# Macaron layer: expert feed-forward, low-rank-key attention, expert feed-forward, pipelined over batches

A Trainium2 kernel in raw Bass, and a series of changes to it. Each change is traced through the code, then its result is given.

The kernel runs three stages per batch: A and C are gated expert feed-forwards, and B is attention with a softmax that subtracts the row maximum. `turn_steps` lays the steps of several batches into 32 slots per turn, and every engine walks that same list, with the middle turns in a `Fori` loop. X has four SBUF slots, indexed by batch modulo 4; PE results go through a three-bank PSUM ring for VectorE, another three-bank ring for ScalarE, and two accumulation banks. Semaphore counts worked out in advance by `At.count` order producers against consumers across engines and DMAs. DMAs issued from the sync engine load X, stack the query and key halves into `qs` and `ks`, and store the result.

## The inputs

The reference program's inputs, by name, type and shape:

~~~text
L0_attn_x: float32 [16, 512, 128]
L0_attn_Wq: float32 [256, 128]
L0_attn_Wkv_down: float32 [64, 128]
L0_attn_Wk_up: float32 [256, 64]
L0_attn_Wv_up: float32 [256, 64]
L0_attn_Wo: float32 [128, 256]
L0_ffn_gate_w: float32 [8, 128]
L0_ffn_gate_b: float32 [8]
L0_ffn_w1: float32 [8, 128, 256]
L0_ffn_b1: float32 [8, 256]
L0_ffn_w2: float32 [8, 256, 128]
L0_ffn_b2: float32 [8, 128]
~~~

## The kernel

This version passes the check below.

~~~python
from contextlib import ExitStack
import concourse.bass as bass
from concourse import mybir
from concourse.alu_op_type import AluOpType as ALU
F32 = mybir.dt.float32
F32R = mybir.dt.float32r
I32 = mybir.dt.int32
ACT = mybir.ActivationFunctionType
AX = mybir.AxisListType
P = 128
EPS = 1e-5
RSQRT_MAGIC = 0x5F3759DF
NEWTON_STEPS = 3
EXPERTS, UNITS = 8, 16
TILES, HEADS, GROUP = 4, 8, 4
GROUPS = HEADS // GROUP
LAG = 3
def turn_steps(t, batches):
    slots = [[] for _ in range(2 * UNITS)]
    def put(slot, stage, batch, name, k=0):
        if 0 <= batch < batches:
            slots[slot].append((stage, batch, name, k))
    for half, stage, b in ((0, "A", t), (UNITS, "C", t - 2)):
        for u in range(UNITS):
            if u % 2 == 0 and u // 2 + 1 < EXPERTS:
                put(half + u, stage, b, "gb", u // 2 + 1)
            put(half + u, stage, b, "h", u)
            if u >= LAG:
                put(half + u, stage, b, "y", u - LAG)
    for half, stage, b in ((UNITS, "A", t), (0, "C", t - 3)):
        for i in range(LAG):
            put(half + i, stage, b, "y", UNITS - LAG + i)
        put(half + LAG - 1, stage, b, "fix")
        put(half + 5, stage, b, "back")
    put(6, "C", t - 3, "store")
    put(UNITS + 5, "A", t + 1, "load")
    b = t - 1
    for n in range(2):
        put(2 + n, "B", b, "v", n)
    for n in range(HEADS * TILES):
        put(n // 2, "B", b, "max", n)
    put(10, "B", b, "mrow", 0)
    put(UNITS + 2, "B", b, "mrow", 1)
    for n in range(HEADS * TILES):
        put(UNITS + n // 2, "B", b, "s", n)
    late = [(3, "pv", 0), (5, "pv", 1), (7, "pv", 2), (9, "pv", 3), (12, "sum", 0), (13, "pv", 4), (14, "pv", 5),
            (15, "pv", 6), (17, "pv", 7), (21, "sum", 1), (23, "wo", 0), (24, "back", 0)]
    for g, start in enumerate((5, 15)):
        for kt in range(1, TILES):
            late += [(start + 2 * (kt - 1) + j // 2, "add", (g * TILES + kt) * GROUP + j) for j in range(GROUP)]
    for at, name, k in late:
        if at < UNITS:
            put(UNITS + at, "B", b, name, k)
        else:
            put(at - UNITS, "B", b - 1, name, k)
    for at, stage, b in ((8, "C", t - 2), (UNITS + 8, "A", t + 1)):
        put(at, stage, b, "norm")
        put(at + 2, stage, b, "xT")
        put(at + 4, stage, b, "logits")
        put(at + 6, stage, b, "gT")
        put(at + 7, stage, b, "gb", 0)
    put(UNITS + 6, "B", t, "norm")
    put(UNITS + 8, "B", t, "xT")
    for g, at in enumerate((9, 13)):
        put(UNITS + at, "B", t, "q", g)
        put(UNITS + at + 1, "B", t, "k", g)
    return [step for slot in slots for step in slot]
def start_steps():
    return [("A", 0, n, 0) for n in ("load", "norm", "xT", "logits", "gT", "gb")]
ADDS = {
    "d_full": {"xT": 1, "logits": 2, "gT": 1, "h": 1, "back": 1, "q": 1, "k": 1, "max": 1, "mrow": 1, "sum": 1},
    "a_full": {"gb": 1, "v": 1, "s": 1, "wo": 1},
    "xn_done": {"norm": 1},
    "lg_done": {"logits": 1},
    "ex_done": {"logits": 1},
    "g_done": {"logits": 1},
    "hh_done": {"h": 1},
    "hl_done": {"h": 1},
    "y_used": {"y": 1},
    "y_full": {"fix": 1},
    "yT_done": {"fix": 1},
    "q_stacked": {"q": 16 * 3 * GROUP},
    "k_stacked": {"k": 16 * 3 * GROUP},
    "m_stacked": {"mrow": 32},
    "p_used": {"pv": 1},
    "p_added": {"add": 1},
    "o_read": {"sum": 1},
    "o_done": {"sum": 1},
    "x_in": {"load": 16},
    "x_out": {"store": 16},
}
ADDS["d_done"] = ADDS["d_full"]
ADDS["a_done"] = ADDS["a_full"]
def macaron_kernel(nc, x, wq, wkv_down, wk_up, wv_up, wo, gate_w, gate_b, w1, b1, w2, b2, out):
    BATCHES, TOKENS, D = x.shape
    HID = w1.shape[2]
    RANK = wkv_down.shape[0]
    HD = wq.shape[0]
    DH = HD // HEADS
    SCALE = float(DH) ** -0.5
    assert D == P and TOKENS == TILES * P and HID == 2 * P and HD == GROUPS * P and w1.shape[0] == EXPERTS
    STACK = 3 * DH
    KROWS = STACK + 2
    GROWS = 72
    D_RING, A_RING, X_RING = 3, 3, 4
    H_RING, GB_RING, P_RING = 4, 4, TILES
    FIRST_LOOPED, LAST_LOOPED = 3, BATCHES - 2
    LOOPS = LAST_LOOPED - FIRST_LOOPED + 1
    turns = [turn_steps(t, BATCHES) for t in range(BATCHES + 3)]
    before = start_steps() + [st for t in range(FIRST_LOOPED) for st in turns[t]]
    body = turns[FIRST_LOOPED]
    after = [st for t in range(LAST_LOOPED + 1, BATCHES + 3) for st in turns[t]]
    per_body = {sem: sum(adds.get(st[2], 0) for st in body) for sem, adds in ADDS.items()}
    assert per_body["d_full"] % D_RING == 0 and per_body["a_full"] % A_RING == 0
    counts = {}
    for sem, adds in ADDS.items():
        n = 0
        for st in start_steps() + [st for steps in turns for st in steps]:
            n += adds.get(st[2], 0)
            if st[2] in adds:
                counts[sem, st] = n
    with ExitStack() as ctx:
        def sb(name, shape, dt=F32):
            return ctx.enter_context(nc.sbuf_tensor(name, shape, dt))
        def sem(name):
            return ctx.enter_context(nc.semaphore(name))
        X = sb("X", [P, X_RING, TILES, D])
        w1h, w1l = sb("w1h", [P, EXPERTS * HID], F32R), sb("w1l", [P, EXPERTS * HID], F32R)
        w2h, w2l = sb("w2h", [P, UNITS, D], F32R), sb("w2l", [P, UNITS, D], F32R)
        wqkv_h, wqkv_l = sb("wqkv_h", [P, 3, HD], F32R), sb("wqkv_l", [P, 3, HD], F32R)
        wo_h, wo_l = sb("wo_h", [P, GROUPS, D], F32R), sb("wo_l", [P, GROUPS, D], F32R)
        gw_h, gw_l = sb("gw_h", [P, EXPERTS], F32R), sb("gw_l", [P, EXPERTS], F32R)
        neg_b1 = sb("neg_b1", [P, UNITS])
        b1_masked = sb("b1_masked", [P, UNITS, EXPERTS])
        gate_bias = sb("gate_bias", [P, TILES, EXPERTS])
        first_wins = sb("first_wins", [P, TILES, EXPERTS])
        b2_sb = sb("b2_sb", [EXPERTS, D])
        corr_f = sb("corr_f", [EXPERTS, D])
        corr = sb("corr", [GROWS, D], F32R)
        pick = sb("pick", [GROWS, EXPERTS, P], F32R)
        ident = sb("ident", [P, P])
        ones = sb("ones", [P, DH])
        stats, mv = sb("stats", [P, TILES, 6]), sb("mv", [P, TILES, 2])
        veps, rstd, nt = sb("veps", [P, TILES]), sb("rstd", [P, TILES]), sb("nt", [P, TILES])
        half_bits = sb("half_bits", [P, TILES], I32)
        xn = {s: sb("xn" + s, [P, TILES, D]) for s in "ABC"}
        xT_h = {s: sb("xT_h" + s, [P, TOKENS], F32R) for s in "ABC"}
        xT_l = {s: sb("xT_l" + s, [P, TOKENS], F32R) for s in "ABC"}
        lg, ex, pr = (sb(n, [P, TILES, EXPERTS]) for n in ("lg", "ex", "pr"))
        eq, cand, one1, one2, pr2, G = (sb(n, [P, TILES, EXPERTS]) for n in ("eq", "cand", "one1", "one2", "pr2", "G"))
        mx, sm, rs, m1, s1, m2, s2 = (sb(n, [P, TILES]) for n in ("mx", "sm", "rs", "m1", "s1", "m2", "s2"))
        gT = {s: sb("gT" + s, [GROWS, TOKENS], F32R) for s in "AC"}
        gb = sb("gb", [P, GB_RING, TOKENS])
        hg = sb("hg", [P, H_RING, TOKENS])
        hh, hl = sb("hh", [P, H_RING, TOKENS], F32R), sb("hl", [P, H_RING, TOKENS], F32R)
        yT, yT_B = sb("yT", [P, TOKENS]), sb("yT_B", [P, TOKENS])
        nat_h, nat_l = sb("nat_h", [P, 2, TOKENS], F32R), sb("nat_l", [P, 2, TOKENS], F32R)
        qs, ks = sb("qs", [KROWS, HEADS, TOKENS], F32R), sb("ks", [KROWS, HEADS, TOKENS], F32R)
        V = sb("V", [P, TILES, HD])
        neg_m = sb("neg_m", [P, TILES, HEADS])
        mrow_h, mrow_l = sb("mrow_h", [GROUP, TOKENS], F32R), sb("mrow_l", [GROUP, TOKENS], F32R)
        probs = sb("probs", [P, P_RING, GROUP, TOKENS])
        rden, o_n = sb("rden", [P, TOKENS]), sb("o_n", [P, TOKENS])
        o_h, o_l = sb("o_h", [P, GROUPS, TOKENS], F32R), sb("o_l", [P, GROUPS, TOKENS], F32R)
        pick_f = hg[0:GROWS, 0:2, :].rearrange("p a n -> p (a n)").rearrange("p (e n) -> p e n", e=EXPERTS)
        up_T = hg[0:RANK, 2, :]
        w1_raw = probs[:, 0, :, :].rearrange("p a n -> p (a n)")
        w2_raw = probs[:, 1, :, :].rearrange("p a n -> p (a n)").rearrange("p (u d) -> p u d", u=UNITS)
        wq_raw = probs[:, 2, 0, 0:GROUPS * D].rearrange("p (g d) -> p g d", g=GROUPS)
        wo_raw = probs[:, 2, 0, 256:256 + HD]
        wk_raw = probs[:, 2, 1, 0:GROUPS * RANK].rearrange("p (g r) -> p g r", g=GROUPS)
        wv_raw = probs[:, 2, 1, 128:128 + GROUPS * RANK].rearrange("p (g r) -> p g r", g=GROUPS)
        down_raw = probs[0:RANK, 2, 1, 256:256 + D]
        gw_raw = probs[0:EXPERTS, 2, 2, 0:D]
        b1_raw = probs[0:UNITS, 2, 2, 128:128 + P]
        dve_ring = [ctx.enter_context(nc.psum_tensor(f"dve_ring{i}", [P, TOKENS], F32)) for i in range(D_RING)]
        act_ring = [ctx.enter_context(nc.psum_tensor(f"act_ring{i}", [P, TOKENS], F32)) for i in range(A_RING)]
        y_bank = ctx.enter_context(nc.psum_tensor("y_bank", [P, TOKENS], F32))
        o_bank = ctx.enter_context(nc.psum_tensor("o_bank", [P, TOKENS], F32))
        S = {name: sem(name) for name in ADDS}
        d_full, d_done, a_full, a_done = S["d_full"], S["d_done"], S["a_full"], S["a_done"]
        weights_in = sem("weights_in")
        consts_made = sem("consts_made")
        setup_pe = sem("setup_pe")
        setup_dve = sem("setup_dve")
        link = sem("link")
        pool_link = sem("pool_link")
        class At:
            def __init__(self, step, turn):
                self.stage, _, self.name, self.k = self.step = step
                self.turn = turn
                self.batch = step[1] if turn is None else turn + step[1]
            def count(self, name, step=None, k=None, back=0, batch=0, stage=None):
                def key(turn):
                    return (name, (stage or self.stage, self.step[1] + batch + turn, step or self.name,
                                   self.k if k is None else k))
                if self.turn is None:
                    return counts.get(key(0), 0) - back
                n = counts[key(0)] - back
                assert all(counts[key(i)] - back == n + i * per_body[name] for i in range(LOOPS)), (name, self.step)
                return n + self.turn * per_body[name]
            def bank(self, name, ring):
                return (counts[name, self.step] - ADDS[name][self.name]) % ring
        def wait(eng, semaphore, value):
            if isinstance(value, int) and value <= 0:
                return
            eng.wait_ge(semaphore, value)
        def walk(eng, does):
            for step in before:
                if step[2] in does:
                    does[step[2]](At(step, None))
            with eng.Fori(0, LOOPS) as turn:
                for step in body:
                    if step[2] in does:
                        does[step[2]](At(step, turn))
            for step in after:
                if step[2] in does:
                    does[step[2]](At(step, None))
        print("SBUF left", nc.sbuf_bytes_remaining)
        block = ctx.enter_context(nc.Block())
        @block.sync
        def _(sp):
            x_v = x.rearrange("b (p n) d -> b p n d", n=TILES)
            out_v = out.rearrange("b (p n) d -> b p n d", n=TILES)
            for dst, src in (
                (wq_raw, wq.rearrange("(g p) d -> p g d", p=P)), (wo_raw, wo),
                (wk_raw, wk_up.rearrange("(g p) r -> p g r", p=P)),
                (wv_raw, wv_up.rearrange("(g p) r -> p g r", p=P)),
                (down_raw, wkv_down), (gw_raw, gate_w),
                (b1_raw, b1.rearrange("e (h p) -> (e h) p", p=P)),
                (w2_raw, w2.rearrange("e (h p) d -> p (e h) d", p=P)),
                (w1_raw.rearrange("p (e h) -> p e h", e=EXPERTS), w1.rearrange("e p h -> p e h")),
                (b2_sb[:], b2),
            ) + tuple((gate_bias[:, n, :], gate_b.partition_broadcast(P)) for n in range(TILES)):
                sp.dma_start(dst, src).then_inc(weights_in, 16)
            def load(at):
                wait(sp, S["x_in"], at.count("x_in", back=16))
                wait(sp, S["x_out"], at.count("x_out", "store", stage="C", batch=-X_RING))
                sp.dma_start(X[:, at.batch % X_RING, :, :], x_v[at.batch]).then_inc(S["x_in"], 16)
            def qk(at):
                sp.wait_ge(d_done, at.count("d_done"))
                wait(sp, a_full, at.count("a_full", "s", (at.k + 1) * GROUP * TILES - 1, batch=-1))
                kind, g = "qk".index(at.name), at.k
                stack = (qs, ks)[kind]
                halves = ((nat_h, nat_h, nat_l), (nat_h, nat_l, nat_h))[kind]
                for j in range(GROUP):
                    for r, half in enumerate(halves):
                        sp.dma_start(stack[r * DH:(r + 1) * DH, g * GROUP + j, :].bitcast(F32),
                                     half[j * DH:(j + 1) * DH, kind, :].bitcast(F32)).then_inc(S[at.name + "_stacked"], 16)
            def mrow(at):
                sp.wait_ge(d_done, at.count("d_done"))
                for r, row in enumerate((mrow_h, mrow_l)):
                    sp.dma_start(qs[STACK + r:STACK + r + 1, at.k * GROUP:(at.k + 1) * GROUP, :].rearrange("p h n -> p (h n)")
                                 .bitcast(F32), row[:].bitcast(F32)).then_inc(S["m_stacked"], 16)
            def store(at):
                sp.wait_ge(d_done, at.count("d_done", "back", 0))
                sp.dma_start(out_v[at.batch], X[:, at.batch % X_RING, :, :]).then_inc(S["x_out"], 16)
            walk(sp, {"load": load, "q": qk, "k": qk, "mrow": mrow, "store": store})
            sp.wait_ge(S["x_out"], 16 * BATCHES)
        WEIGHT_DMAS = 10 + TILES
        @block.gpsimd
        def _(pool):
            pool.memset(ident[:], 0.0).then_inc(pool_link, 1)
            pool.memset(pick_f, 0.0).then_inc(pool_link, 1)
            pool.memset(ones[:], 1.0)
            for e in range(EXPERTS):
                pool.memset(first_wins[:, :, e:e + 1], float(EXPERTS - e))
            pool.wait_ge(pool_link, 2)
            pool.affine_select(out=ident[:], in_=ident[:], compare_op=ALU.not_equal, fill=1.0, base=0,
                               pattern=[[-1, P]], channel_multiplier=1)
            pool.affine_select(out=pick_f, in_=pick_f, compare_op=ALU.not_equal, fill=1.0, base=0,
                               pattern=[[-1, EXPERTS], [0, P]], channel_multiplier=1).then_inc(pool_link, 1)
            pool.wait_ge(pool_link, 3)
            pool.affine_select(out=pick_f, in_=pick_f, compare_op=ALU.not_equal, fill=1.0, base=-64,
                               pattern=[[-1, EXPERTS], [0, P]], channel_multiplier=1).then_inc(consts_made, 1)
            def h(at):
                slot = at.k % H_RING
                pool.wait_ge(S["hh_done"], at.count("hh_done"))
                pool.tensor_tensor(hl[:, slot, :], hg[:, slot, :], hh[:, slot, :].bitcast(F32),
                                   ALU.subtract).then_inc(S["hl_done"], 1)
            def add(at):
                m, j = divmod(at.k, GROUP)
                kt = m % TILES
                pool.wait_ge(S["p_used"], at.count("p_used", "pv", m))
                if kt > 1:
                    pool.wait_ge(S["p_added"], at.count("p_added", "add", at.k - GROUP))
                pool.tensor_tensor(probs[:, kt, j, :], probs[:, kt - 1, j, :], probs[:, kt, j, :],
                                   ALU.add).then_inc(S["p_added"], 1)
            walk(pool, {"h": h, "add": add})
        @block.scalar
        def _(act):
            def logits(at):
                act.wait_ge(S["lg_done"], at.count("lg_done"))
                act.activation(ex[:], lg[:], ACT.Exp).then_inc(S["ex_done"], 1)
            def gb_(at):
                act.wait_ge(a_full, at.count("a_full"))
                act.activation(gb[:, at.k % GB_RING, :], act_ring[at.bank("a_full", A_RING)][:],
                               ACT.Copy).then_inc(a_done, 1)
            def h(at):
                slot = at.k % H_RING
                act.wait_ge(d_done, at.count("d_done"))
                wait(act, S["y_used"], at.count("y_used", "y", at.k, back=H_RING))
                act.activation(hh[:, slot, :], hg[:, slot, :], ACT.Copy).then_inc(S["hh_done"], 1)
            def fix(at):
                act.wait_ge(S["y_full"], at.count("y_full"))
                act.activation(yT[:], y_bank[:], ACT.Copy).then_inc(S["yT_done"], 1)
            def v(at):
                act.wait_ge(a_full, at.count("a_full"))
                act.activation(V[:, 2 * at.k:2 * at.k + 2, :].rearrange("p n d -> p (n d)"),
                               act_ring[at.bank("a_full", A_RING)][:], ACT.Copy).then_inc(a_done, 1)
            def s_(at):
                m, j = divmod(at.k, GROUP)
                g, kt = divmod(m, TILES)
                act.wait_ge(a_full, at.count("a_full"))
                if j == 0:
                    last_group = {"k": GROUPS - 1, "batch": -1} if g == 0 else {"k": g - 1}
                    if kt < TILES - 1:
                        last_group["k"] = (last_group["k"] * TILES + kt + 2) * GROUP - 1
                        wait(act, S["p_added"], at.count("p_added", "add", **last_group))
                    else:
                        wait(act, d_full, at.count("d_full", "sum", **last_group))
                act.activation(probs[:, m % P_RING, j, :], act_ring[at.bank("a_full", A_RING)][:],
                               ACT.Exp, scale=SCALE).then_inc(a_done, 1)
            def wo_(at):
                act.wait_ge(a_full, at.count("a_full"))
                act.activation(yT_B[:], act_ring[at.bank("a_full", A_RING)][:], ACT.Copy).then_inc(a_done, 1)
            act.wait_ge(weights_in, 16 * WEIGHT_DMAS)
            walk(act, {"logits": logits, "gb": gb_, "h": h, "fix": fix, "v": v, "s": s_, "wo": wo_})
        @block.vector
        def _(dve):
            V_ = nc.vector
            steps_linked = {"norm": 5 + 3 * NEWTON_STEPS, "logits": 16, "gT": 1, "xT": 1, "mrow": 1, "sum": 1, "q": 1, "k": 1}
            per_turn = sum(steps_linked.get(st[2], 0) for st in body)
            linked = {"n": 0, "turn": None}
            def chain(ins):
                linked["n"] += 1
                ins.then_inc(link, 1)
                n, turn = linked["n"], linked["turn"]
                dve.wait_ge(link, n if turn is None else n + turn * per_turn)
            def split_done(hi, lo, src):
                chain(V_.tensor_copy(hi, src))
                return V_.tensor_tensor(lo, src, hi.bitcast(F32), ALU.subtract)
            V_.memset(corr[:].bitcast(F32), 0.0)
            for s in "AC":
                V_.memset(gT[s][:].bitcast(F32), 0.0)
            V_.memset(b1_masked[:], 0.0)
            V_.memset(ks[STACK:KROWS, :, :].bitcast(F32), 1.0)
            dve.wait_ge(weights_in, 16 * WEIGHT_DMAS)
            split_done(w1h[:], w1l[:], w1_raw)
            split_done(w2h[:], w2l[:], w2_raw)
            dve.wait_ge(consts_made, 1)
            V_.tensor_copy(pick[:], pick_f)
            dve.wait_ge(setup_pe, 1)
            split_done(wqkv_h[:, 0, :], wqkv_l[:, 0, :], dve_ring[0][:, 0:HD])
            split_done(wo_h[:].rearrange("p g d -> p (g d)"), wo_l[:].rearrange("p g d -> p (g d)"),
                       dve_ring[0][:, HD:HD + GROUPS * D])
            V_.tensor_copy(up_T, dve_ring[1][0:RANK, :])
            split_done(gw_h[:], gw_l[:], dve_ring[2][:, 0:EXPERTS])
            for e in range(EXPERTS):
                V_.tensor_copy(b1_masked[:, 2 * e:2 * e + 2, e], dve_ring[2][:, EXPERTS + 2 * e:EXPERTS + 2 * e + 2])
            V_.tensor_scalar(neg_b1[:], dve_ring[2][:, EXPERTS:EXPERTS + UNITS], -1.0, None,
                             ALU.mult).then_inc(setup_dve, 1)
            dve.wait_ge(setup_pe, 2)
            split_done(wqkv_h[:, 1:3, :].rearrange("p a n -> p (a n)"),
                       wqkv_l[:, 1:3, :].rearrange("p a n -> p (a n)"), act_ring[0][:])
            chain(V_.tensor_tensor(corr_f[:], act_ring[1][0:EXPERTS, 0:D], b2_sb[:], ALU.add))
            chain(V_.tensor_copy(corr[0:EXPERTS, :], corr_f[:]))
            V_.tensor_copy(corr[64:64 + EXPERTS, :], corr[0:EXPERTS, :])
            V_.tensor_tensor(corr[32:32 + EXPERTS, :], corr_f[:], corr[0:EXPERTS, :].bitcast(F32),
                             ALU.subtract).then_inc(setup_dve, 1)
            def norm(at):
                xb = X[:, at.batch % X_RING, :, :]
                if at.stage == "A":
                    dve.wait_ge(S["x_in"], at.batch * 16 + 16)
                else:
                    dve.wait_ge(d_done, at.count("d_done", "back", stage="AB"["BC".index(at.stage)]))
                for n in range(TILES):
                    last = V_.bn_stats(out=stats[:, n, :], in_=xb[:, n, :])
                chain(last)
                V_.memset(nt[:, 0:1], 0.0)
                for n in range(TILES):
                    last = V_.bn_aggr(mv[:, n, :], stats[:, n, :])
                chain(last)
                chain(V_.tensor_scalar(veps[:], mv[:, :, 1], EPS, None, ALU.add))
                chain(V_.tensor_scalar(half_bits[:], veps[:].bitcast(I32), 1, None, ALU.logical_shift_right))
                last = V_.tensor_scalar(rstd[:].bitcast(I32), half_bits[:], -1.0, float(RSQRT_MAGIC), ALU.mult, ALU.add)
                for _ in range(NEWTON_STEPS):
                    chain(last)
                    chain(V_.tensor_tensor(nt[:], rstd[:], rstd[:], ALU.mult))
                    chain(V_.scalar_tensor_tensor(out=nt[:], in0=nt[:], scalar=-0.5, in1=veps[:], op0=ALU.mult, op1=ALU.mult))
                    last = V_.scalar_tensor_tensor(out=rstd[:], in0=nt[:], scalar=1.5, in1=rstd[:], op0=ALU.add, op1=ALU.mult)
                chain(last)
                for n in range(TILES):
                    last = V_.tensor_scalar(xn[at.stage][:, n, :], xb[:, n, :], mv[:, n, 0:1], rstd[:, n:n + 1],
                                            ALU.subtract, ALU.mult)
                last.then_inc(S["xn_done"], 1)
            def ring(at):
                dve.wait_ge(d_full, at.count("d_full"))
                return dve_ring[at.bank("d_full", D_RING)]
            def xT(at):
                split_done(xT_h[at.stage][:], xT_l[at.stage][:], ring(at)[:]).then_inc(d_done, 1)
            def wide(small):
                return small.unsqueeze(2).to_broadcast([P, TILES, EXPERTS])
            def logits(at):
                bank = ring(at)
                V_.tensor_tensor(lg[:], bank[:, 0:TILES * EXPERTS].rearrange("p (n e) -> p n e", n=TILES),
                                 gate_bias[:], ALU.add).then_inc(d_done, 2)
                dve.wait_ge(d_done, at.count("d_done"))
                chain(V_.tensor_reduce(mx[:], lg[:], AX.X, ALU.max))
                V_.tensor_tensor(lg[:], lg[:], wide(mx[:]), ALU.subtract).then_inc(S["lg_done"], 1)
                dve.wait_ge(S["ex_done"], at.count("ex_done"))
                chain(V_.tensor_reduce(sm[:], ex[:], AX.X, ALU.add))
                chain(V_.reciprocal(rs[:], sm[:]))
                chain(V_.tensor_tensor(pr[:], ex[:], wide(rs[:]), ALU.mult))
                chain(V_.tensor_reduce(m1[:], pr[:], AX.X, ALU.max))
                chain(V_.tensor_tensor(eq[:], pr[:], wide(m1[:]), ALU.is_equal))
                chain(V_.tensor_tensor(cand[:], eq[:], first_wins[:], ALU.mult))
                chain(V_.tensor_reduce(s1[:], cand[:], AX.X, ALU.max))
                chain(V_.tensor_tensor(one1[:], cand[:], wide(s1[:]), ALU.is_equal))
                chain(V_.scalar_tensor_tensor(out=pr2[:], in0=one1[:], scalar=-2.0, in1=pr[:], op0=ALU.mult, op1=ALU.add))
                chain(V_.tensor_reduce(m2[:], pr2[:], AX.X, ALU.max))
                chain(V_.tensor_tensor(eq[:], pr2[:], wide(m2[:]), ALU.is_equal))
                chain(V_.tensor_tensor(cand[:], eq[:], first_wins[:], ALU.mult))
                chain(V_.tensor_reduce(s2[:], cand[:], AX.X, ALU.max))
                chain(V_.tensor_tensor(one2[:], cand[:], wide(s2[:]), ALU.is_equal))
                chain(V_.tensor_tensor(one2[:], one2[:], one1[:], ALU.add))
                V_.scalar_tensor_tensor(out=G[:], in0=pr[:], scalar=0.5, in1=one2[:], op0=ALU.mult,
                                        op1=ALU.mult).then_inc(S["g_done"], 1)
            def gT_(at):
                bank = ring(at)
                rows = gT[at.stage]
                chain(V_.tensor_copy(rows[0:EXPERTS, :], bank[0:EXPERTS, :]))
                V_.tensor_copy(rows[32:32 + EXPERTS, :], rows[0:EXPERTS, :])
                V_.tensor_tensor(rows[64:64 + EXPERTS, :], bank[0:EXPERTS, :], rows[0:EXPERTS, :].bitcast(F32),
                                 ALU.subtract).then_inc(d_done, 1)
            def h(at):
                wait(dve, S["hl_done"], at.count("hl_done", back=H_RING))
                if at.k % 2 == 0:
                    dve.wait_ge(a_done, at.count("a_done", "gb", at.k // 2))
                V_.scalar_tensor_tensor(out=hg[:, at.k % H_RING, :], in0=ring(at)[:], scalar=neg_b1[:, at.k:at.k + 1],
                                        in1=gb[:, (at.k // 2) % GB_RING, :], op0=ALU.max, op1=ALU.mult).then_inc(d_done, 1)
            def back(at):
                xb = X[:, at.batch % X_RING, :, :].rearrange("p n d -> p (n d)")
                V_.tensor_tensor(xb, ring(at)[:], xb, ALU.add).then_inc(d_done, 1)
            def qk(at):
                slot, stacked = "qk".index(at.name), at.name + "_stacked"
                wait(dve, S[stacked], at.count(stacked, back=ADDS[stacked][at.name]))
                split_done(nat_h[:, slot, :], nat_l[:, slot, :], ring(at)[:]).then_inc(d_done, 1)
            def max_(at):
                head, n = divmod(at.k, TILES)
                V_.tensor_reduce(neg_m[:, n, head:head + 1], ring(at)[:], AX.X, ALU.max, negate=True).then_inc(d_done, 1)
            def mrow(at):
                bank = ring(at)
                wait(dve, S["m_stacked"], at.count("m_stacked", back=32))
                split_done(mrow_h[:], mrow_l[:], bank[0:GROUP, :]).then_inc(d_done, 1)
            def sum_(at):
                g = at.k
                V_.reciprocal(rden[:], ring(at)[:]).then_inc(d_done, 1)
                dve.wait_ge(d_done, at.count("d_done"))
                V_.tensor_tensor(o_n[:], o_bank[:], rden[:], ALU.mult).then_inc(S["o_read"], 1)
                dve.wait_ge(S["o_read"], at.count("o_read", "sum", g))
                chain(V_.tensor_copy(o_h[:, g, :], o_n[:]))
                V_.tensor_tensor(o_l[:, g, :], o_n[:], o_h[:, g, :].bitcast(F32), ALU.subtract).then_inc(S["o_done"], 1)
            does = {"norm": norm, "xT": xT, "logits": logits, "gT": gT_, "h": h, "back": back, "q": qk, "k": qk,
                    "max": max_, "mrow": mrow, "sum": sum_}
            for step in before:
                if step[2] in does:
                    does[step[2]](At(step, None))
            with dve.Fori(0, LOOPS) as turn:
                linked["turn"], start = turn, linked["n"]
                for step in body:
                    if step[2] in does:
                        does[step[2]](At(step, turn))
                assert linked["n"] - start == per_turn
            linked["n"] += (LOOPS - 1) * per_turn
            linked["turn"] = None
            for step in after:
                if step[2] in does:
                    does[step[2]](At(step, None))
        @block.tensor
        def _(pe):
            def product3(dst, wh, wl, mh, ml, start=True, stop=True):
                pe_mm(dst, wh, mh, start=start, stop=False)
                pe_mm(dst, wl, mh, start=False, stop=False)
                return pe_mm(dst, wh, ml, start=False, stop=stop)
            def pe_mm(dst, w, m, start=True, stop=True):
                return nc.tensor.matmul(dst, w, m, start=start, stop=stop)
            pe.wait_ge(weights_in, 16 * WEIGHT_DMAS)
            pe.wait_ge(consts_made, 1)
            for g in range(GROUPS):
                nc.tensor.transpose(dve_ring[0][:, g * P:(g + 1) * P], wq_raw[:, g, :], ident[:])
                nc.tensor.transpose(dve_ring[0][:, HD + g * D:HD + (g + 1) * D], wo_raw[:, g * P:(g + 1) * P], ident[:])
                nc.tensor.transpose(dve_ring[1][0:RANK, g * P:(g + 1) * P], wk_raw[:, g, :], ident[:])
                nc.tensor.transpose(dve_ring[1][0:RANK, HD + g * P:HD + (g + 1) * P], wv_raw[:, g, :], ident[:])
            nc.tensor.transpose(dve_ring[2][:, 0:EXPERTS], gw_raw, ident[0:EXPERTS, 0:EXPERTS])
            nc.tensor.transpose(dve_ring[2][:, EXPERTS:EXPERTS + UNITS], b1_raw,
                                ident[0:UNITS, 0:UNITS]).then_inc(setup_pe, 1)
            pe.wait_ge(setup_dve, 1)
            pe_mm(act_ring[0][:], down_raw, up_T)
            for u in range(UNITS):
                last = pe_mm(act_ring[1][0:EXPERTS, 0:D], b1_masked[:, u, :], w2_raw[:, u, :],
                             start=(u == 0), stop=(u == UNITS - 1))
            last.then_inc(setup_pe, 1)
            pe.wait_ge(setup_dve, 2)
            def ring_d(at):
                wait(pe, d_done, at.count("d_done", back=D_RING + ADDS["d_full"][at.name] - 1))
                return dve_ring[at.bank("d_full", D_RING)]
            def ring_a(at):
                wait(pe, a_done, at.count("a_done", back=A_RING))
                return act_ring[at.bank("a_full", A_RING)]
            def tokens(n):
                return slice(n * P, (n + 1) * P)
            def xT(at):
                bank = ring_d(at)
                pe.wait_ge(S["xn_done"], at.count("xn_done", "norm", 0))
                for n in range(TILES):
                    last = nc.tensor.transpose(bank[:, tokens(n)], xn[at.stage][:, n, :], ident[:])
                last.then_inc(d_full, 1)
            def logits(at):
                bank = ring_d(at)
                pe.wait_ge(d_done, at.count("d_done", "xT", 0))
                for n in range(TILES):
                    last = product3(bank[:, n * EXPERTS:(n + 1) * EXPERTS], xT_h[at.stage][:, tokens(n)], xT_l[at.stage][:, tokens(n)],
                                    gw_h[:], gw_l[:])
                last.then_inc(d_full, 2)
            def gT_(at):
                bank = ring_d(at)
                pe.wait_ge(S["g_done"], at.count("g_done", "logits", 0))
                for n in range(TILES):
                    last = nc.tensor.transpose(bank[0:EXPERTS, tokens(n)], G[:, n, :], ident[:])
                last.then_inc(d_full, 1)
            def gb_(at):
                bank = ring_a(at)
                if at.k == 0:
                    pe.wait_ge(d_done, at.count("d_done", "gT", 0))
                pe_mm(bank[:], pick[:, at.k, :], gT[at.stage][:]).then_inc(a_full, 1)
            def h(at):
                product3(ring_d(at)[:], w1h[:, at.k * P:(at.k + 1) * P], w1l[:, at.k * P:(at.k + 1) * P],
                         xT_h[at.stage][:], xT_l[at.stage][:]).then_inc(d_full, 1)
            def y(at):
                slot = at.k % H_RING
                pe.wait_ge(S["hl_done"], at.count("hl_done", "h"))
                if at.k == 0:
                    wait(pe, S["yT_done"], at.count("yT_done", "fix", 0, back=1))
                product3(y_bank[:], w2h[:, at.k, :], w2l[:, at.k, :], hh[:, slot, :], hl[:, slot, :],
                         start=at.k == 0, stop=False).then_inc(S["y_used"], 1)
            def fix(at):
                pe_mm(y_bank[:], corr[:], gT[at.stage][:], start=False, stop=True).then_inc(S["y_full"], 1)
            def back(at):
                bank = ring_d(at)
                if at.stage == "B":
                    pe.wait_ge(a_done, at.count("a_done", "wo", 0))
                else:
                    pe.wait_ge(S["yT_done"], at.count("yT_done", "fix", 0))
                for n in range(TILES):
                    last = nc.tensor.transpose(bank[:, tokens(n)], (yT_B if at.stage == "B" else yT)[:, tokens(n)], ident[:])
                last.then_inc(d_full, 1)
            def qk(at):
                bank, kind, g = ring_d(at), "qk".index(at.name), at.k
                if at.k == 0:
                    pe.wait_ge(d_done, at.count("d_done", "xT", 0))
                product3(bank[:], wqkv_h[:, kind, g * P:(g + 1) * P], wqkv_l[:, kind, g * P:(g + 1) * P],
                         xT_h[at.stage][:], xT_l[at.stage][:]).then_inc(d_full, 1)
            def v(at):
                bank = ring_a(at)
                for i in range(2):
                    n = 2 * at.k + i
                    last = product3(bank[:, i * HD:(i + 1) * HD], xT_h[at.stage][:, tokens(n)], xT_l[at.stage][:, tokens(n)],
                                    wqkv_h[:, 2, :], wqkv_l[:, 2, :])
                last.then_inc(a_full, 1)
            def max_(at):
                head, n = divmod(at.k, TILES)
                bank = ring_d(at)
                if at.k % (GROUP * TILES) == 0:
                    pe.wait_ge(S["q_stacked"], at.count("q_stacked", "q", head // GROUP))
                    pe.wait_ge(S["k_stacked"], at.count("k_stacked", "k", head // GROUP))
                pe_mm(bank[:], qs[0:STACK, head, tokens(n)], ks[0:STACK, head, :]).then_inc(d_full, 1)
            def mrow(at):
                bank = ring_d(at)
                pe.wait_ge(d_done, at.count("d_done", "max", (at.k + 1) * GROUP * TILES - 1))
                for n in range(TILES):
                    last = nc.tensor.transpose(bank[0:GROUP, tokens(n)], neg_m[:, n, at.k * GROUP:(at.k + 1) * GROUP],
                                               ident[:])
                last.then_inc(d_full, 1)
            def s_(at):
                m, j = divmod(at.k, GROUP)
                g, kt = divmod(m, TILES)
                bank = ring_a(at)
                if kt == 0 and j == 0:
                    pe.wait_ge(S["m_stacked"], at.count("m_stacked", "mrow", g))
                head = g * GROUP + j
                pe_mm(bank[:], ks[:, head, tokens(kt)], qs[:, head, :]).then_inc(a_full, 1)
            def pv(at):
                g, kt = divmod(at.k, TILES)
                pe.wait_ge(a_done, at.count("a_done", "s", at.k * GROUP + GROUP - 1))
                if kt == 0:
                    wait(pe, S["o_read"], at.count("o_read", "sum", g, back=1))
                for j in range(GROUP):
                    head = g * GROUP + j
                    last = nc.tensor.matmul(o_bank[j * DH:(j + 1) * DH, :], V[:, kt, head * DH:(head + 1) * DH],
                                            probs[:, at.k % P_RING, j, :], start=kt == 0, stop=kt == TILES - 1)
                last.then_inc(S["p_used"], 1)
            def sum_(at):
                bank = ring_d(at)
                pe.wait_ge(S["p_added"], at.count("p_added", "add", (at.k + 1) * TILES * GROUP - 1))
                for j in range(GROUP):
                    last = nc.tensor.matmul(bank[j * DH:(j + 1) * DH, :], ones[:], probs[:, TILES - 1, j, :], start=True, stop=True)
                last.then_inc(d_full, 1)
            def wo_(at):
                bank = ring_a(at)
                pe.wait_ge(S["o_done"], at.count("o_done", "sum", GROUPS - 1))
                for g in range(GROUPS):
                    last = product3(bank[:], wo_h[:, g, :], wo_l[:, g, :], o_h[:, g, :], o_l[:, g, :],
                                    start=g == 0, stop=g == GROUPS - 1)
                last.then_inc(a_full, 1)
            walk(pe, {"xT": xT, "logits": logits, "gT": gT_, "gb": gb_, "h": h, "y": y, "fix": fix, "back": back,
                      "q": qk, "k": qk, "v": v, "max": max_, "mrow": mrow, "s": s_, "pv": pv, "sum": sum_, "wo": wo_})
_INS = ['L0_attn_x', 'L0_attn_Wq', 'L0_attn_Wkv_down', 'L0_attn_Wk_up', 'L0_attn_Wv_up', 'L0_attn_Wo',
        'L0_ffn_gate_w', 'L0_ffn_gate_b', 'L0_ffn_w1', 'L0_ffn_b1', 'L0_ffn_w2', 'L0_ffn_b2']
def kernel(**inputs):
    import numpy as _np
    import concourse.bacc as _bacc
    from concourse import mybir as _mybir
    from concourse.bass_utils import run_bass_kernel_spmd as _run
    nc = _bacc.Bacc("TRN2", target_bir_lowering=False, num_devices=1)
    arrays, args = {}, []
    for name in _INS:
        a = _np.ascontiguousarray(inputs[name])
        arrays[f"in_{name}_dram"] = a
        args.append(nc.dram_tensor(f"in_{name}_dram", a.shape, _mybir.dt.from_np(a.dtype), kind="ExternalInput").ap())
    shape = inputs['L0_attn_x'].shape
    args.append(nc.dram_tensor("out_0_dram", shape, _mybir.dt.float32, kind="ExternalOutput").ap())
    macaron_kernel(nc, *args)
    r = _run(nc, [arrays], core_ids=[0])
    return r.results[0]["out_0_dram"]
~~~

## The check

Each version is built for the chip and then run in the instruction-level simulator with its race detector on. The run must end, and the outputs must be finite and agree with the reference within bounds. A version can fail by a data race (a PSUM bank conflict among them), a semaphore race, a deadlock, NaN or inf, wrong values, a read of memory that it has not written, or a refusal by the build. The simulator fills memory that was never written with NaN and refuses most reads of bytes that still belong to an earlier tile.

## Change 1, to the kernel above

~~~diff
--- before.py
+++ after.py
@@ -61,9 +61,10 @@
         put(at + 7, stage, b, "gb", 0)
     put(UNITS + 6, "B", t, "norm")
     put(UNITS + 8, "B", t, "xT")
-    for g, at in enumerate((9, 13)):
-        put(UNITS + at, "B", t, "q", g)
-        put(UNITS + at + 1, "B", t, "k", g)
+    put(UNITS + 9, "B", t, "q", 0)
+    put(UNITS + 10, "B", t, "k", 0)
+    put(UNITS + 15, "B", t, "q", 1)
+    put(0, "B", t - 1, "k", 1)
     return [step for slot in slots for step in slot]
 def start_steps():
     return [("A", 0, n, 0) for n in ("load", "norm", "xT", "logits", "gT", "gb")]
@@ -201,6 +202,8 @@
                 return n + self.turn * per_body[name]
             def bank(self, name, ring):
                 return (counts[name, self.step] - ADDS[name][self.name]) % ring
+        def x_place(eng, at):
+            return at.batch % X_RING if at.turn is None else eng.snap(at.batch % X_RING)
         def wait(eng, semaphore, value):
             if isinstance(value, int) and value <= 0:
                 return
@@ -216,7 +219,6 @@
             for step in after:
                 if step[2] in does:
                     does[step[2]](At(step, None))
-        print("SBUF left", nc.sbuf_bytes_remaining)
         block = ctx.enter_context(nc.Block())
         @block.sync
         def _(sp):
@@ -234,12 +236,13 @@
             ) + tuple((gate_bias[:, n, :], gate_b.partition_broadcast(P)) for n in range(TILES)):
                 sp.dma_start(dst, src).then_inc(weights_in, 16)
             def load(at):
-                wait(sp, S["x_in"], at.count("x_in", back=16))
+                place = x_place(sp, at)
+                if at.turn is None:
+                    wait(sp, S["xn_done"], at.count("xn_done", "norm", batch=-1))
                 wait(sp, S["x_out"], at.count("x_out", "store", stage="C", batch=-X_RING))
-                sp.dma_start(X[:, at.batch % X_RING, :, :], x_v[at.batch]).then_inc(S["x_in"], 16)
+                sp.dma_start(X[:, place, :, :], x_v[at.batch]).then_inc(S["x_in"], 16)
             def qk(at):
                 sp.wait_ge(d_done, at.count("d_done"))
-                wait(sp, a_full, at.count("a_full", "s", (at.k + 1) * GROUP * TILES - 1, batch=-1))
                 kind, g = "qk".index(at.name), at.k
                 stack = (qs, ks)[kind]
                 halves = ((nat_h, nat_h, nat_l), (nat_h, nat_l, nat_h))[kind]
@@ -253,8 +256,9 @@
                     sp.dma_start(qs[STACK + r:STACK + r + 1, at.k * GROUP:(at.k + 1) * GROUP, :].rearrange("p h n -> p (h n)")
                                  .bitcast(F32), row[:].bitcast(F32)).then_inc(S["m_stacked"], 16)
             def store(at):
+                place = x_place(sp, at)
                 sp.wait_ge(d_done, at.count("d_done", "back", 0))
-                sp.dma_start(out_v[at.batch], X[:, at.batch % X_RING, :, :]).then_inc(S["x_out"], 16)
+                sp.dma_start(out_v[at.batch], X[:, place, :, :]).then_inc(S["x_out"], 16)
             walk(sp, {"load": load, "q": qk, "k": qk, "mrow": mrow, "store": store})
             sp.wait_ge(S["x_out"], 16 * BATCHES)
         WEIGHT_DMAS = 10 + TILES
@@ -374,6 +378,7 @@
                     dve.wait_ge(S["x_in"], at.batch * 16 + 16)
                 else:
                     dve.wait_ge(d_done, at.count("d_done", "back", stage="AB"["BC".index(at.stage)]))
+                V_.memset(nt[:, 0:1], 0.0)
                 for n in range(TILES):
                     last = V_.bn_stats(out=stats[:, n, :], in_=xb[:, n, :])
                 chain(last)
@@ -440,7 +445,7 @@
                 V_.scalar_tensor_tensor(out=hg[:, at.k % H_RING, :], in0=ring(at)[:], scalar=neg_b1[:, at.k:at.k + 1],
                                         in1=gb[:, (at.k // 2) % GB_RING, :], op0=ALU.max, op1=ALU.mult).then_inc(d_done, 1)
             def back(at):
-                xb = X[:, at.batch % X_RING, :, :].rearrange("p n d -> p (n d)")
+                xb = X[:, x_place(dve, at), :, :].rearrange("p n d -> p (n d)")
                 V_.tensor_tensor(xb, ring(at)[:], xb, ALU.add).then_inc(d_done, 1)
             def qk(at):
                 slot, stacked = "qk".index(at.name), at.name + "_stacked"
~~~

The change moves group 1's `q` and `k` steps later, removes `qk`'s `a_full` wait, limits `load`'s ordering on earlier loads to an `xn_done` wait outside the loop, snaps some `X` indices, and adds a memset. Two things are to be checked: whether every `s` read of `qs` and `ks` precedes their overwriting DMAs, and whether each load lands before the next can increment `x_in`.

In slot 31 of turn t, `s` 30 and 31 of batch t-1 are put before `put(UNITS + 15, "B", t, "q", 1)`, and `k` 1 follows in slot 0 of the next turn. `q` 0 and `k` 0 stand in slots 25 and 26, after `s` 15 in slot 23. SP's `qk` waits on its own step's `d_done`, which DVE raises only after that step's `d_full` from PE. The Trainium skill's page "TensorE: Matmul & The Clock Gate" has matmuls start and complete in program order, so each group's 16 `s` reads end before its DMAs.

Loads 1, 2 and 3 lie outside the loop. Load b waits on `xn_done` of stage A's norm b-1, which itself waited for `x_in` to reach 16b.

In the loop, load t+1 waits on the store of t-3, which waits on stage C's `back` in slot 5. On DVE's in-order queue, stage A's norm of t came earlier, in slot 24 of turn t-1, so load t has landed. The added memset writes `nt`, which Newton's first `tensor_tensor` overwrites before any read.

Verdict: it passes the check.

Result: the version passed the check.

## Change 2, on top of change 1

~~~diff
--- before.py
+++ after.py
@@ -61,10 +61,9 @@
         put(at + 7, stage, b, "gb", 0)
     put(UNITS + 6, "B", t, "norm")
     put(UNITS + 8, "B", t, "xT")
-    put(UNITS + 9, "B", t, "q", 0)
-    put(UNITS + 10, "B", t, "k", 0)
-    put(UNITS + 15, "B", t, "q", 1)
-    put(0, "B", t - 1, "k", 1)
+    for g, at in enumerate((9, 13)):
+        put(UNITS + at, "B", t, "q", g)
+        put(UNITS + at + 1, "B", t, "k", g)
     return [step for slot in slots for step in slot]
 def start_steps():
     return [("A", 0, n, 0) for n in ("load", "norm", "xT", "logits", "gT", "gb")]
@@ -373,7 +372,7 @@
             V_.tensor_tensor(corr[32:32 + EXPERTS, :], corr_f[:], corr[0:EXPERTS, :].bitcast(F32),
                              ALU.subtract).then_inc(setup_dve, 1)
             def norm(at):
-                xb = X[:, at.batch % X_RING, :, :]
+                xb = X[:, x_place(dve, at), :, :]
                 if at.stage == "A":
                     dve.wait_ge(S["x_in"], at.batch * 16 + 16)
                 else:
~~~

The change puts group 1's `q` and `k` steps at slots `UNITS + 13` and `UNITS + 14`, and makes `norm` index `X` through `x_place`. Two things are to be checked: whether `norm` reads the `X` slot that `load` and `back` wrote for its batch, and whether the previous batch's `s` matmuls finish reading `qs` and `ks` before `qk`'s DMAs overwrite them.

In the loop body `norm` runs for stages C, B and A with batches turn+1, turn+3 and turn+4, and `x_place` snaps each modulo 4. Stage B's `back` writes batch turn+1, stage A's `back` batch turn+3, and `load` fills batch turn+4. The waits on `d_done` and `x_in` still stand before `bn_stats`, so `norm` reads the right slot, complete.

`s` n of batch t-1 sits in slot 16 + n // 2, so `s` 28 and 29 are in slot 30, and 30 and 31 in slot 31. `q` 1 of batch t is now in slot 29, so PE issues its matmuls before these four. SP's `qk` waits only on that step's `d_done`, which needs `d_full` from the `q` 1 matmuls and nothing later on PE.

Turn 1 is the first with both: the DMAs of batch 1 write rows 0 to 95 of `qs` for heads 4 to 7, while `s` 28 of batch 0 still has to read `qs[:, head, :]` for head 4. `k` 1 in slot 30 likewise precedes `s` 30 and 31 on `ks`, but its DMAs are issued after those of `q` 1.

Verdict: it fails with a data race.

Result: the version failed with a data race.

~~~text
RaceCondition: Single-core race (core 0)
WRITE(qs) without proper synchronization with prior op READ(qs) which is PE instruction #435, but this WRITE is only synchronized with PE instructions through #434. The current op is SDMA packets on HWDGE queue of SP (qSPDynamicHW) engines 0,1,2,3,4,5,6,7,8,9,10,11,12,13,14,15 (#92 on engine 0).
Prior Instruction I-6037 :  PE Matmult wait:S[a_done]>=44 out=[dt.float32@act_ring1_set:[[512, 128], [1, 512]]] in=[dt.float32r@qs_set+2048:[[4096, 98], [1, 512]], dt.float32r@ks_set+2432:[[4096, 98], [1, 128]]] start_tensor_calc=True stop_tensor_calc=True tile_size=(128, 128) tile_position=(0, 0)  update:S[a_full]++1
[cut]
~~~

## Change 3, on top of change 1

~~~diff
--- before.py
+++ after.py
@@ -256,9 +256,8 @@
                     sp.dma_start(qs[STACK + r:STACK + r + 1, at.k * GROUP:(at.k + 1) * GROUP, :].rearrange("p h n -> p (h n)")
                                  .bitcast(F32), row[:].bitcast(F32)).then_inc(S["m_stacked"], 16)
             def store(at):
-                place = x_place(sp, at)
                 sp.wait_ge(d_done, at.count("d_done", "back", 0))
-                sp.dma_start(out_v[at.batch], X[:, place, :, :]).then_inc(S["x_out"], 16)
+                sp.dma_start(out_v[at.batch], X[:, at.batch % X_RING, :, :]).then_inc(S["x_out"], 16)
             walk(sp, {"load": load, "q": qk, "k": qk, "mrow": mrow, "store": store})
             sp.wait_ge(S["x_out"], 16 * BATCHES)
         WEIGHT_DMAS = 10 + TILES
@@ -373,7 +372,7 @@
             V_.tensor_tensor(corr[32:32 + EXPERTS, :], corr_f[:], corr[0:EXPERTS, :].bitcast(F32),
                              ALU.subtract).then_inc(setup_dve, 1)
             def norm(at):
-                xb = X[:, at.batch % X_RING, :, :]
+                xb = X[:, x_place(dve, at), :, :]
                 if at.stage == "A":
                     dve.wait_ge(S["x_in"], at.batch * 16 + 16)
                 else:
~~~

The change makes `store` index `X` with the plain expression `at.batch % X_RING` and makes `norm` index it through `x_place`. Two things are to be checked: whether the snapped index in `norm` names its batch's `X` slot on every loop turn, and whether `store` sends the slot that `back` finished before `load` refills it.

In the loop body `norm` belongs to stages C, B and A with batches turn+1, turn+3 and turn+4. `eng.snap(at.batch % X_RING)` is called inside `norm`, within the `Fori` body, so each trip computes it afresh; outside the loop it is a Python integer. Stage B's `back` writes batch turn+1, stage A's `back` batch turn+3 and `load` fills batch turn+4, giving the same three slots. `norm` waits on `d_done` or `x_in` before `bn_stats` reads them.

`store` has batch turn, slot turn % 4, whether the index is snapped or plain. Stage C's `back` adds into that slot one step slot earlier, and `sp.wait_ge(d_done, at.count("d_done", "back", 0))` holds the store until the add is complete. `load` of batch turn+4 uses the same slot and waits for `x_out` to reach 16(turn+1), which that store's DMA supplies after reading the slot.

The `xn_done` wait still separates loads 1, 2 and 3 outside the loop, so `x_in` counts one landed load at a time there.

Verdict: it passes the check.

Result: the version passed the check.

## Change 4, on top of change 1

~~~diff
--- before.py
+++ after.py
@@ -237,8 +237,6 @@
                 sp.dma_start(dst, src).then_inc(weights_in, 16)
             def load(at):
                 place = x_place(sp, at)
-                if at.turn is None:
-                    wait(sp, S["xn_done"], at.count("xn_done", "norm", batch=-1))
                 wait(sp, S["x_out"], at.count("x_out", "store", stage="C", batch=-X_RING))
                 sp.dma_start(X[:, place, :, :], x_v[at.batch]).then_inc(S["x_in"], 16)
             def qk(at):
@@ -373,7 +371,7 @@
             V_.tensor_tensor(corr[32:32 + EXPERTS, :], corr_f[:], corr[0:EXPERTS, :].bitcast(F32),
                              ALU.subtract).then_inc(setup_dve, 1)
             def norm(at):
-                xb = X[:, at.batch % X_RING, :, :]
+                xb = X[:, x_place(dve, at), :, :]
                 if at.stage == "A":
                     dve.wait_ge(S["x_in"], at.batch * 16 + 16)
                 else:
~~~

The change removes `load`'s `xn_done` wait for steps outside the loop and makes `norm` index `X` through `x_place`. Two things are to be checked: whether the snapped index in `norm` names the slot that `load` filled for its batch, and whether `x_in` reaching `at.batch * 16 + 16` means that batch's load has fully landed.

In the loop body stage A's `norm` has batch turn+4, and `load` snaps turn+4 too, modulo 4 in both. Stages B and C name batches turn+3 and turn+1, the ones that the `back` steps wrote. Outside the loop both indices are plain integers, so the slot is the right one.

SP meets load 0 in `start_steps` and load 1 in slot 21 of turn 0. Between them it has no step: turn 0's `mrow` and slot-0 `k` carry batch -1 and its `store` batch -3, so none of them is put, and `q` begins in slot 25. Load 1's one remaining wait asks for `x_out` of batch -3; that count is absent, so the value is 0 and `wait` returns.

Both DMAs span 128 partitions and add 16 to `x_in`. The Trainium skill's page "DMA: Bandwidth & Descriptors" says each of 16 engines posts its own +1, and a later DMA's early completions can fill an earlier one's count. Twelve increments from load 0 and four from load 1 satisfy norm 0's `at.batch * 16 + 16`, which is 16. `bn_stats` may then read `X` slot 0 with four engines' data missing, on a chip as well.

Verdict: it fails with a semaphore race.

Result: the version failed with a semaphore race.

~~~text
SemaphoreRace: DVE (I-2596) waits for semaphore $118 x_in >= 16, which can be met by SP (I-66) (incremented it to 16) and also by SP (I-67) (incremented it to 32): on hardware the wait may pass after either.
~~~

## Change 5, on top of change 1

~~~diff
--- before.py
+++ after.py
@@ -61,10 +61,9 @@
         put(at + 7, stage, b, "gb", 0)
     put(UNITS + 6, "B", t, "norm")
     put(UNITS + 8, "B", t, "xT")
-    put(UNITS + 9, "B", t, "q", 0)
-    put(UNITS + 10, "B", t, "k", 0)
-    put(UNITS + 15, "B", t, "q", 1)
-    put(0, "B", t - 1, "k", 1)
+    for g, at in enumerate((9, 13)):
+        put(UNITS + at, "B", t, "q", g)
+        put(UNITS + at + 1, "B", t, "k", g)
     return [step for slot in slots for step in slot]
 def start_steps():
     return [("A", 0, n, 0) for n in ("load", "norm", "xT", "logits", "gT", "gb")]
@@ -373,12 +372,11 @@
             V_.tensor_tensor(corr[32:32 + EXPERTS, :], corr_f[:], corr[0:EXPERTS, :].bitcast(F32),
                              ALU.subtract).then_inc(setup_dve, 1)
             def norm(at):
-                xb = X[:, at.batch % X_RING, :, :]
+                xb = X[:, x_place(dve, at), :, :]
                 if at.stage == "A":
                     dve.wait_ge(S["x_in"], at.batch * 16 + 16)
                 else:
                     dve.wait_ge(d_done, at.count("d_done", "back", stage="AB"["BC".index(at.stage)]))
-                V_.memset(nt[:, 0:1], 0.0)
                 for n in range(TILES):
                     last = V_.bn_stats(out=stats[:, n, :], in_=xb[:, n, :])
                 chain(last)
~~~

The change puts group 1's `q` and `k` steps at slots `UNITS + 13` and `UNITS + 14`, indexes `X` in `norm` through `x_place`, and removes the memset before `bn_stats`. Two things are to be checked: whether `qk`'s DMAs into `qs` and `ks` follow the previous batch's last `s` reads, and whether `norm`'s `bn_stats` reads its batch's completed `X` slot without that memset.

`qk` on SP keeps one wait, `sp.wait_ge(d_done, at.count("d_done"))`. For `q` 1 DVE raises that count after splitting the step's bank, which required `d_full` from the `q` 1 matmuls. `for g, at in enumerate((9, 13))` puts `q` 1 of batch t in slot 29 and `k` 1 in slot 30. Steps `s` 28 to 31 of batch t-1 fill slots 30 and 31, so on PE they follow `q` 1, and its `d_done` says nothing about them.

`s` 28 has j = 0, g = 1 and kt = 3, and reads `qs[:, head, :]` for head 4. In turn 1 the first `q` 1 DMA of batch 1 writes rows 0 to 31 of that head while the matmul of batch 0 is unordered against it. `k` 1 has the same fault on `ks` against `s` 30 and 31, but SP issues it later.

`norm` waits on `x_in` or the preceding `back` before `bn_stats`, and its snapped index is the batch modulo 4. The deleted memset wrote only `nt`, so that place holds; previous-batch scores can still be computed from overwritten queries.

Verdict: it fails with a data race.

Result: the version failed with a data race.

~~~text
RaceCondition: Single-core race (core 0)
WRITE(qs) without proper synchronization with prior op READ(qs) which is PE instruction #435, but this WRITE is only synchronized with PE instructions through #434. The current op is SDMA packets on HWDGE queue of SP (qSPDynamicHW) engines 0,1,2,3,4,5,6,7,8,9,10,11,12,13,14,15 (#92 on engine 0).
Prior Instruction I-6022 :  PE Matmult wait:S[a_done]>=44 out=[dt.float32@act_ring1_set:[[512, 128], [1, 512]]] in=[dt.float32r@qs_set+2048:[[4096, 98], [1, 512]], dt.float32r@ks_set+2432:[[4096, 98], [1, 128]]] start_tensor_calc=True stop_tensor_calc=True tile_size=(128, 128) tile_position=(0, 0)  update:S[a_full]++1
[cut]
~~~
